# Linear attention, top-two expert routing, convolution and feed-forward layers over 2048 tokens

A Trainium2 kernel in Tile, and a series of changes to it. Each change is traced through the code, then its result is given.

The kernel takes 2048 tokens as four blocks of 512 and first runs `attention0` on all four, with `interleaved` advancing the generator chains one `yield` at a time. A router then picks two of eight experts per token, gives every token-choice pair a slot in tiles of 256, and 23 `expert` chains gather their tokens from `x1`, apply the fetched weights and store into the DRAM tile `ys`. Four `rest_of_block` chains, one step apart, gather the two expert rows per token and run convolution, four linear attention layers, a feed-forward layer and the gated layers of `last`. Matrix products go to one-bank `ps` tiles in PSUM, and the vector and scalar engines empty them into SBUF pools with fixed slot counts per tag. Tile generates all semaphores, and a slot passes to the next tile of its tag once every access to the earlier tile is done.

## The inputs

The reference program's inputs, by name, type and shape:

~~~text
L0_attn_x: float32 [8, 256, 128]
L0_attn_W_q: float32 [128, 128]
L0_attn_W_k: float32 [128, 128]
L0_attn_W_v: float32 [128, 128]
L0_ffn_Wr1: float32 [128, 64]
L0_ffn_br1: float32 [64]
L0_ffn_ln_scale: float32 [64]
L0_ffn_ln_bias: float32 [64]
L0_ffn_Wr2: float32 [64, 8]
L0_ffn_br2: float32 [8]
L0_ffn_W1: float32 [8, 128, 1024]
L0_ffn_b1: float32 [8, 1024]
L0_ffn_W2: float32 [8, 512, 128]
L0_ffn_b2: float32 [8, 128]
L1_attn_conv1_w: float32 [512, 1, 5]
L1_attn_conv1_b: float32 [512]
L1_attn_conv2_w: float32 [128, 4, 5]
L1_attn_conv2_b: float32 [128]
L1_attn_ln0_g: float32 [128]
L1_attn_ln0_b: float32 [128]
L1_attn_Wq: float32 [4, 128, 128]
L1_attn_bq: float32 [4, 128]
L1_attn_Wk: float32 [4, 128, 128]
L1_attn_bk: float32 [4, 128]
L1_attn_Wv: float32 [4, 128, 128]
L1_attn_bv: float32 [4, 128]
L1_attn_lnA_g: float32 [4, 128]
L1_attn_lnA_b: float32 [4, 128]
L1_attn_W1: float32 [128, 512]
L1_attn_b1: float32 [512]
L1_attn_W2: float32 [512, 128]
L1_attn_b2: float32 [128]
L1_attn_ln2_g: float32 [128]
L1_attn_ln2_b: float32 [128]
L1_ffn_w1_w: float32 [512, 128]
L1_ffn_w1_s: float32 [512]
L1_ffn_w2_w: float32 [512, 128]
L1_ffn_w2_s: float32 [512]
L1_ffn_h1_w: float32 [512, 512]
L1_ffn_h1_s: float32 [512]
L1_ffn_h2_w: float32 [512, 512]
L1_ffn_h2_s: float32 [512]
L1_ffn_w3_w: float32 [128, 512]
L1_ffn_w3_s: float32 [128]
~~~

## The kernel

This version passes the check below.

~~~python
from contextlib import ExitStack
import numpy as np
import concourse.bass as bass
import concourse.tile as tile
from concourse import mybir
from concourse._compat import with_exitstack
from concourse.masks import make_identity
F32 = mybir.dt.float32
I32 = mybir.dt.int32
AF = mybir.ActivationFunctionType
ALU = mybir.AluOpType
AX = mybir.AxisListType
PSUM = bass.MemoryType.PSUM
P = 128
B, N, D = 8, 256, 128
T = B * N
NB = 4
TB = T // NB
NT = TB // P
BB = TB // N
E, F = 8, 512
FC = F // P
R = 64
L, NH = 4, 16
HD = D // NH
J, KW = 4, 5
PADN = N + KW - 1
CG = 32
NG = D // CG
SHIFT = 0.21
K = 2
TS = 256
SH = TS // P
NTT = T // P
NX = (K * T + E * (TS - 1)) // TS
SLOTS = NX * TS
WP = {"w1": (0, 2 * F), "w2": (2 * F, 2 * F + FC * D)}
WP["b1"] = (WP["w2"][1], WP["w2"][1] + 2 * FC)
WP["b2"] = (WP["b1"][1], WP["b1"][1] + D)
WPACK = WP["b2"][1]
HALVES = np.concatenate([np.arange(0, D, 2), np.arange(1, D, 2)])
_COLS = [
    ("conv1_b", NG), ("conv2_b", 1),
    ("bq", L), ("bk", L), ("ln0_g", 1), ("ln0_b", 1), ("lnA_g", L), ("lnA_b", L), ("fb1", FC), ("fb2", 1), ("w1_s", FC), ("w2_s", FC), ("h1_s", FC), ("h2_s", FC), ("w3_s", 1),
]
_ROWS = [
    ("br1", R), ("br2", E), ("bv", L * D), ("ln2_g", D), ("ln2_b", D),
]
_TABS = [
    ("cosT", N), ("sinT", N), ("cos", NT * D), ("ssin", NT * D), ("rot", D), ("turned", 1), ("heads", D), ("head", NH), ("rev", E),
    ("before", P), ("iota", P), ("token", NTT), ("later", E * NTT), ("full", E * T // TS),
]
def _offsets(spec):
    at, found = 0, {}
    for name, n in spec:
        found[name] = (at, at + n)
        at += n
    return found, at
COLS, N_COLS = _offsets(_COLS)
ROWS, N_ROWS = _offsets(_ROWS)
TABS, N_TABS = _offsets(_TABS)
def _tables():
    inv = np.float32(1.0) / np.float32(10000.0) ** (np.arange(0, D, 2, dtype=np.float32) / np.float32(D))
    freqs = np.repeat(np.arange(N, dtype=np.float32)[:, None] * inv[None, :], 2, axis=-1).astype(np.float32)
    cos, sin = np.cos(freqs)[:, HALVES], np.sin(freqs)[:, HALVES]
    ssin = sin * np.where(np.arange(D) < D // 2, -1.0, 1.0).astype(np.float32)
    rot = np.zeros((D, D), np.float32)
    even = np.arange(D // 2)
    rot[even + D // 2, even] = -1.0
    rot[even, even + D // 2] = 1.0
    head = (HALVES[:, None] // HD == np.arange(NH)[None, :]).astype(np.float32)
    heads = np.repeat(head, HD, axis=1) / np.float32(N)
    def every(a):
        return np.tile(np.asarray(a, np.float32), (P, 1))
    def by_token(a):
        return np.tile(a.reshape(N // P, P, D).transpose(1, 0, 2).reshape(P, -1), (1, BB))
    parts = {
        "turned": SHIFT * rot.sum(axis=0)[:, None],
        "cosT": cos.T, "sinT": sin.T, "cos": by_token(cos), "ssin": by_token(ssin), "rot": rot, "heads": heads,
        "head": head / np.float32(N), "rev": every(np.arange(E, 0, -1)),
        "before": np.triu(np.ones((P, P)), 1), "iota": every(np.arange(P)),
        "token": np.arange(NTT)[None, :] * P + np.arange(P)[:, None],
        "later": every(np.tile(np.arange(NTT) > 0, E)), "full": every(np.tile(np.arange(T // TS) * TS / N, E)),
    }
    tabs = np.concatenate([parts[n] for n, _ in _TABS], axis=1).astype(np.float32)
    return np.ascontiguousarray(tabs)
@with_exitstack
def tile_network(ctx: ExitStack, tc: tile.TileContext, a: dict, out: bass.AP):
    nc = tc.nc
    const = ctx.enter_context(tc.tile_pool(name="const", bufs=1))
    stream = ctx.enter_context(tc.tile_pool(name="stream", bufs=12))
    feat = ctx.enter_context(tc.tile_pool(name="feat", bufs=7))
    hidp = ctx.enter_context(tc.tile_pool(name="hid", bufs=5))
    small = ctx.enter_context(tc.tile_pool(name="small", bufs=6))
    psp = ctx.enter_context(tc.tile_pool(name="ps", bufs=8, space=PSUM))
    first = ctx.enter_context(ExitStack())
    once = first.enter_context(tc.tile_pool(name="once", bufs=1))
    expp = first.enter_context(tc.tile_pool(name="experts", bufs=4))
    dram = ctx.enter_context(tc.tile_pool(name="dram", bufs=1, space=bass.MemoryType.DRAM))
    tmpp = first.enter_context(tc.tile_pool(name="tmp", bufs=10))
    def res():
        return stream.tile([P, NT, D], F32, tag="res", name="res")
    def featT():
        return feat.tile([P, TB], F32, tag="featT", name="featT")
    def hidden():
        return hidp.tile([P, J * BB * PADN], F32, tag="hid", name="hid")
    def tmp():
        return tmpp.tile([P, TB], F32, tag="tmp", name="tmp")
    def ps():
        return psp.tile([P, TB], F32, tag="ps", name="ps")
    def by_tile(ap, n=NT):
        return ap.rearrange("p (i d) -> p i d", i=n)
    def load(shape, src, tag, pool=const):
        t = pool.tile(shape, F32, tag=tag, name=tag)
        nc.gpsimd.dma_start(out=t, in_=src)
        return t
    def interleaved(chains, apart=0):
        chains = list(chains)
        results, going = [None] * len(chains), list(range(len(chains)))
        turn = 0
        while going:
            turn += 1
            for i in list(going):
                if turn <= i * apart:
                    continue
                try:
                    next(chains[i])
                except StopIteration as end:
                    results[i] = end.value
                    going.remove(i)
        return results
    ident = const.tile([P, P], F32, tag="ident", name="ident")
    make_identity(nc, ident)
    ones = const.tile([P, P], F32, tag="ones", name="ones")
    nc.gpsimd.memset(ones, 1.0 / N)
    shifts = const.tile([P, P], F32, tag="shifts", name="shifts")
    nc.gpsimd.memset(shifts, SHIFT)
    minus_half = const.tile([P, NT], F32, tag="minus_half", name="minus_half")
    nc.gpsimd.memset(minus_half, -0.5)
    xs = []
    for blk in range(NB):
        x = res()
        nc.sync.dma_start(
            out=x, in_=a["x"][blk * TB : (blk + 1) * TB, :].rearrange("(i p) d -> p i d", p=P)
        )
        xs.append(x)
    wqkv = load([P, 3 * D], a["wqkv"], "wqkv", once)
    wr1 = load([P, R], a["Wr1"], "wr1", once)
    wr2 = load([R, E], a["Wr2"], "wr2", once)
    lnr = load([R, 2], a["lnr"], "lnr", once)
    cols = load([P, N_COLS], a["cols"], "cols")
    rows = load([P, N_ROWS], a["rows"].partition_broadcast(P), "rows")
    tabs = load([P, N_TABS], a["tabs"], "tabs")
    wq = load([P, L, D], a["Wq"].rearrange("l d c -> d l c"), "wq")
    wk = load([P, L, D], a["Wk"].rearrange("l d c -> d l c"), "wk")
    wv = load([P, L, D], a["Wv"].rearrange("l d c -> d l c"), "wv")
    fw1 = load([P, F], a["fW1"], "fw1")
    fw2 = load([P, FC, D], a["fW2"].rearrange("(c p) d -> p c d", p=P), "fw2")
    g1 = load([P, F], a["w1T"], "g1")
    g2 = load([P, F], a["w2T"], "g2")
    gh1 = load([P, FC, F], a["h1T"].rearrange("(c p) o -> p c o", p=P), "gh1")
    gh2 = load([P, FC, F], a["h2T"].rearrange("(c p) o -> p c o", p=P), "gh2")
    g3 = load([P, FC, D], a["w3T"].rearrange("(c p) o -> p c o", p=P), "g3")
    def col(name, i=0):
        at = COLS[name][0] + i
        return cols[:, at : at + 1]
    def row(name, i=0, n=None):
        at, end = ROWS[name]
        n = n or end - at
        return rows[:, at + i * n : at + (i + 1) * n]
    def tab(name):
        return tabs[:, TABS[name][0] : TABS[name][1]]
    taps1 = load([P, KW, J * CG], a["taps1"].rearrange("p (k m) -> p k m", k=KW), "taps1")
    taps2 = load([P, NG, KW, CG], a["taps2"].rearrange("p (g k c) -> p g k c", g=NG, k=KW), "taps2")
    def rsqrt(src, n, op, scalar):
        v = small.tile([P, n], F32, tag=f"rs_v{n}", name="rs_v")
        nc.vector.tensor_scalar(v, src, scalar, None, op)
        half = small.tile([P, n], I32, tag=f"rs_i{n}", name="rs_i")
        nc.vector.tensor_single_scalar(half, v.bitcast(I32), 1, ALU.logical_shift_right)
        y = small.tile([P, n], F32, tag=f"rs_y{n}", name="rs_y")
        nc.vector.tensor_scalar(y.bitcast(I32), half, -1.0, float(0x5F3759DF), ALU.mult, ALU.add)
        nc.vector.tensor_scalar(v, v, -0.5, None, ALU.mult)
        t = small.tile([P, n], F32, tag=f"rs_t{n}", name="rs_t")
        for _ in range(3):
            nc.vector.tensor_mul(t, y, v)
            nc.vector.tensor_mul(t, t, y)
            nc.vector.scalar_tensor_tensor(y, t, 1.5, y, ALU.add, ALU.mult)
        return y
    def layernorm(dst, src, eps):
        width = src.shape[-1]
        stats = small.tile([P, NT, 6], F32, tag="stats", name="stats")
        mv = small.tile([P, NT, 2], F32, tag="mv", name="mv")
        for i in range(NT):
            nc.vector.bn_stats(stats[:, i, :], src[:, i, :])
            nc.vector.bn_aggr(mv[:, i, :], stats[:, i, :])
        rstd = rsqrt(mv[:, :, 1], NT, ALU.add, eps)
        for i in range(NT):
            nc.vector.tensor_scalar(
                dst[:, i, :], src[:, i, :], mv[:, i, 0:1], rstd[:, i : i + 1], ALU.subtract, ALU.mult
            )
    def normalised(dst, src, eps):
        mv = small.tile([P, NT, 2], F32, tag="mv", name="mv")
        stats = small.tile([P, NT, 6], F32, tag="stats", name="stats")
        for i in range(NT):
            nc.vector.bn_stats(stats[:, i, :], src[:, i, :])
            nc.vector.bn_aggr(mv[:, i, :], stats[:, i, :])
        rstd = small.tile([P, NT], F32, tag="rstd", name="rstd")
        nc.gpsimd.tensor_scalar_add(rstd, mv[:, :, 1], eps)
        nc.gpsimd.tensor_tensor(rstd, rstd, minus_half, ALU.pow)
        shift = small.tile([P, NT], F32, tag="shift", name="shift")
        nc.vector.scalar_tensor_tensor(shift, mv[:, :, 0], -1.0, rstd, ALU.mult, ALU.mult)
        for i in range(NT):
            nc.scalar.activation(
                dst[:, i, :], src[:, i, :], AF.Identity, bias=shift[:, i : i + 1], scale=rstd[:, i : i + 1]
            )
        return dst
    def transposed(src):
        p = ps()
        for i in range(NT):
            nc.tensor.transpose(p[:, i * P : (i + 1) * P], src[:, i, :], ident)
        return p
    def to_feat(src):
        p = transposed(src)
        t = featT()
        nc.scalar.copy(t, p)
        return t
    def scaled_feat(n, g, b):
        t = featT()
        nc.scalar.activation(t, transposed(n), AF.Identity, bias=b, scale=g)
        return t
    def to_tokens(srcT):
        p = ps()
        for i in range(NT):
            nc.tensor.transpose(p[:, i * P : (i + 1) * P], srcT[:, i * P : (i + 1) * P], ident)
        return by_tile(p)
    def dense(w, src, n_in=1):
        p = ps()
        for c in range(n_in):
            nc.tensor.matmul(p, lhsT=w(c), rhs=src(c), start=(c == 0), stop=(c == n_in - 1))
        return p
    def attention0(x):
        xT = to_feat(x)
        yield
        qkv = hidden()[:, : NT * 3 * D].rearrange("p (i s d) -> p i s d", i=NT, s=3)
        sums = small.tile([P, NT, 2], F32, tag="sums", name="sums")
        for i in range(NT):
            p = ps()
            nc.tensor.matmul(p[:, : 3 * D], lhsT=xT[:, i * P : (i + 1) * P], rhs=wqkv, start=True, stop=True)
            nc.scalar.copy(qkv[:, i].rearrange("p s d -> p (s d)"), p[:, : 3 * D])
        yield
        sq = once.tile([P, NT, 2, D], F32, tag="sq", name="sq", bufs=2)
        for i in range(NT):
            nc.vector.tensor_mul(sq[:, i], qkv[:, i, 0:2, :], qkv[:, i, 0:2, :])
        nc.vector.tensor_reduce(sums, sq, AX.X, ALU.add)
        rn = rsqrt(sums.rearrange("p i s -> p (i s)"), 2 * NT, ALU.max, 1e-24)
        yield
        kv = by_tile(tmp())
        for i in range(NT):
            nc.vector.scalar_tensor_tensor(
                kv[:, i, :], qkv[:, i, 1, :], rn[:, 2 * i + 1 : 2 * i + 2], qkv[:, i, 2, :], ALU.mult, ALU.mult
            )
        feats = ps()
        tiles = NT // BB
        for b in range(BB):
            for i in range(tiles):
                nc.tensor.matmul(
                    feats[:, b * D : (b + 1) * D], lhsT=ones, rhs=kv[:, b * tiles + i, :],
                    start=(i == 0), stop=(i == tiles - 1),
                )
        yield
        s = by_tile(tmp())
        for i in range(NT):
            b = i // tiles
            nc.vector.scalar_tensor_tensor(
                s[:, i, :], qkv[:, i, 0, :], rn[:, 2 * i : 2 * i + 1], feats[:, b * D : (b + 1) * D], ALU.mult, ALU.mult
            )
        nc.vector.tensor_add(s, s, x)
        y = res()
        layernorm(y, s, 1e-5)
        return y
    xs = interleaved(attention0(x) for x in xs)
    x1 = dram.tile([T, D], F32, tag="x1", name="x1")
    for blk in range(NB):
        nc.sync.dma_start(out=x1[blk * TB : (blk + 1) * TB, :].rearrange("(i p) d -> p i d", p=P), in_=xs[blk])
    logits = once.tile([P, NB * NT, E], F32, tag="logits", name="logits")
    xTs = [to_feat(x) for x in xs]
    def router(blk):
        p = ps()[:, : NT * R].rearrange("p (i r) -> p i r", i=NT)
        for i in range(NT):
            nc.tensor.matmul(p[:, i, :], lhsT=xTs[blk][:, i * P : (i + 1) * P], rhs=wr1, start=True, stop=True)
        h = tmp()[:, : NT * R].rearrange("p (i r) -> p i r", i=NT)
        nc.vector.tensor_add(h, p, row("br1").unsqueeze(1).to_broadcast([P, NT, R]))
        yield
        hn = tmp()[:, : NT * R].rearrange("p (i r) -> p i r", i=NT)
        layernorm(hn, h, 1e-6)
        yield
        pT = ps()
        for i in range(NT):
            nc.tensor.transpose(pT[:R, i * P : (i + 1) * P], hn[:, i, :], ident)
        hT = tmp()
        nc.scalar.activation(hT[:R, :], pT[:R, :], AF.Gelu_apprx_tanh, bias=lnr[:, 1:2], scale=lnr[:, 0:1])
        yield
        pl = ps()[:, : NT * E].rearrange("p (i e) -> p i e", i=NT)
        for i in range(NT):
            nc.tensor.matmul(pl[:, i, :], lhsT=hT[:R, i * P : (i + 1) * P], rhs=wr2, start=True, stop=True)
        nc.vector.tensor_add(
            logits[:, blk * NT : (blk + 1) * NT, :], pl, row("br2").unsqueeze(1).to_broadcast([P, NT, E])
        )
    interleaved(router(blk) for blk in range(NB))
    wide = [P, NTT, E]
    def every(name):
        return once.tile(wide, F32, tag=name, name=name)
    def each(name):
        return once.tile([P, NTT], F32, tag=name, name=name)
    def spread(v):
        return v.unsqueeze(2).to_broadcast(wide)
    probs, key, rest = every("probs"), every("key"), every("rest")
    tops = once.tile([P, K, NTT, E], F32, tag="tops", name="tops")
    top1, top2 = tops[:, 0], tops[:, 1]
    m0, km, den = each("m0"), each("km"), each("den")
    share = [const.tile([P, NTT], F32, tag=f"share{k}", name=f"share{k}") for k in range(K)]
    m1, m2 = share
    rev = tab("rev").unsqueeze(1).to_broadcast(wide)
    nc.vector.tensor_reduce(m0, logits, AX.X, ALU.max)
    nc.vector.tensor_sub(probs, logits, spread(m0))
    nc.scalar.activation(probs, probs, AF.Exp)
    nc.vector.tensor_reduce(den, probs, AX.X, ALU.add)
    nc.vector.reciprocal(den, den)
    nc.vector.tensor_mul(probs, probs, spread(den))
    def top(dst, best, src):
        nc.vector.tensor_reduce(best, src, AX.X, ALU.max)
        nc.vector.tensor_tensor(key, src, spread(best), ALU.is_equal)
        nc.vector.tensor_mul(key, key, rev)
        nc.vector.tensor_reduce(km, key, AX.X, ALU.max)
        nc.vector.tensor_tensor(dst, key, spread(km), ALU.is_equal)
    top(top1, m1, probs)
    nc.vector.scalar_tensor_tensor(rest, top1, -2.0, probs, ALU.mult, ALU.add)
    top(top2, m2, rest)
    taken = once.tile([P, E, NTT], F32, tag="taken", name="taken")
    nc.vector.tensor_add(taken, top1.rearrange("p i e -> p e i"), top2.rearrange("p i e -> p e i"))
    upto = once.tile([P, E, NTT], F32, tag="upto", name="upto")
    nc.vector.tensor_tensor_scan(
        upto.rearrange("p e i -> p (e i)"), tab("later"), taken.rearrange("p e i -> p (e i)"), 0.0, ALU.mult, ALU.add
    )
    per_lane = upto[:, :, NTT - 1]
    pc = ps()
    nc.tensor.matmul(pc[:, 0:E], lhsT=ones, rhs=per_lane, start=True, stop=True)
    nc.tensor.matmul(pc[:, E : 2 * E], lhsT=tab("before"), rhs=per_lane, start=True, stop=True)
    def few(name, n=E, dt=F32):
        return once.tile([P, n], dt, tag=name, name=name)
    over = once.tile([P, E, T // TS], F32, tag="over", name="over")
    nc.vector.tensor_tensor(
        over, tab("full").rearrange("p (e j) -> p e j", e=E), pc[:, 0:E].unsqueeze(2).to_broadcast([P, E, T // TS]), ALU.is_lt
    )
    ntile, end, base = few("ntile"), few("end"), few("base")
    nc.vector.tensor_reduce(ntile, over, AX.X, ALU.add)
    nc.vector.tensor_tensor_scan(end, tab("later")[:, 1:2].to_broadcast([P, E]), ntile, 0.0, ALU.mult, ALU.add)
    nc.vector.tensor_sub(base, end, ntile)
    nc.vector.tensor_scalar(base, base, float(TS), -1.0, ALU.mult, ALU.add)
    nc.vector.tensor_add(base, base, pc[:, E : 2 * E])
    nc.vector.tensor_add(upto, upto, base.unsqueeze(2).to_broadcast([P, E, NTT]))
    at = once.tile([P, K, NTT, E], F32, tag="at", name="at")
    nc.vector.tensor_mul(at, tops, upto.rearrange("p e i -> p i e").unsqueeze(1).to_broadcast([P, K, NTT, E]))
    slot = once.tile([P, K, NTT], F32, tag="slot", name="slot")
    nc.vector.tensor_reduce(slot, at, AX.X, ALU.add)
    slots = const.tile([P, K, NTT], I32, tag="slots", name="slots")
    nc.vector.tensor_copy(slots, slot)
    ended = once.tile([P, NX, E], F32, tag="ended", name="ended")
    nc.vector.tensor_tensor(
        ended, end.unsqueeze(1).to_broadcast([P, NX, E]), tab("iota")[:, :NX].unsqueeze(2).to_broadcast([P, NX, E]), ALU.is_le
    )
    owner, owners = few("owner", NX), few("owners", NX, I32)
    nc.vector.tensor_reduce(owner, ended, AX.X, ALU.add)
    nc.vector.tensor_scalar_min(owners, owner, float(E - 1))
    F16 = mybir.dt.float16
    KN = K * NTT
    NC = SLOTS // P
    lo, hi = few("lo", KN, I32), few("hi", KN, I32)
    flat = slots.rearrange("p k i -> p (k i)")
    nc.vector.tensor_single_scalar(lo, flat, P - 1, ALU.bitwise_and)
    nc.vector.tensor_single_scalar(hi, flat, P.bit_length() - 1, ALU.logical_shift_right)
    oh_lo = hidden()[:, : KN * P // 2].bitcast(F16).rearrange("p (n s) -> p n s", n=KN)
    oh_hi = once.tile([P, KN, NC], F16, tag="oh_hi", name="oh_hi")
    token = tab("token").unsqueeze(2)
    pt = ps()
    step = NTT // 2
    for c in range(0, KN, step):
        nc.vector.tensor_tensor(
            oh_hi[:, c : c + step], hi[:, c : c + step].unsqueeze(2).to_broadcast([P, step, NC]),
            tab("iota")[:, :NC].unsqueeze(1).to_broadcast([P, step, NC]), ALU.is_equal,
        )
        nc.vector.tensor_tensor(
            oh_lo[:, c : c + step], lo[:, c : c + step].unsqueeze(2).to_broadcast([P, step, P]),
            tab("iota").unsqueeze(1).to_broadcast([P, step, P]), ALU.is_equal,
        )
        i = c % NTT
        nc.gpsimd.tensor_mul(
            oh_hi[:, c : c + step], oh_hi[:, c : c + step], token[:, i : i + step].to_broadcast([P, step, NC])
        )
        for n in range(c, c + step):
            nc.tensor.matmul(pt[:, :NC], lhsT=oh_lo[:, n, :], rhs=oh_hi[:, n, :], start=(n == 0), stop=(n == KN - 1))
    source = const.tile([P, NC], I32, tag="source", name="source")
    nc.vector.tensor_copy(source, pt[:, :NC])
    nc.vector.tensor_add(den, m1, m2)
    nc.vector.reciprocal(den, den)
    nc.vector.tensor_mul(m1, m1, den)
    nc.vector.tensor_mul(m2, m2, den)
    ys = dram.tile([SLOTS, D], F32, tag="ys", name="ys")
    def fetch(t):
        e = nc.sync.value_load(owners[0:1, t : t + 1], min_val=0, max_val=E - 1)
        w = expp.tile([P, WPACK], F32, tag="w", name="w", bufs=3)
        nc.sync.dma_start(out=w, in_=a["experts"][bass.ds(e, 1)].rearrange("o p c -> (o p) c"))
        xg = expp.tile([P, SH, D], F32, tag="xg", name="xg")
        for j in range(SH):
            nc.gpsimd.indirect_dma_start(
                out=xg[:, j, :], out_offset=None, in_=x1,
                in_offset=bass.IndirectOffsetOnAxis(ap=source[:, t * SH + j : t * SH + j + 1], axis=0),
            )
        return w, xg
    def expert(t, w, xg):
        def part(name, at, n):
            return w[:, WP[name][0] + at : WP[name][0] + at + n]
        p = ps()
        for j in range(SH):
            nc.tensor.transpose(p[:, j * P : (j + 1) * P], xg[:, j, :], ident)
        xT = tmp()[:, :TS]
        nc.scalar.copy(xT, p[:, :TS])
        yield
        g = hidden()[:, : FC * TS].rearrange("p (c t) -> p c t", c=FC)
        for c in range(FC):
            p = ps()
            for half in (1, 0):
                nc.tensor.matmul(
                    p[:, half * TS : (half + 1) * TS], lhsT=part("w1", half * F + c * P, P), rhs=xT, start=True, stop=True
                )
            gl = tmp()[:, :TS]
            nc.scalar.activation(gl, p[:, TS : 2 * TS], AF.Gelu_apprx_tanh, bias=part("b1", FC + c, 1))
            nc.vector.scalar_tensor_tensor(g[:, c, :], p[:, :TS], part("b1", c, 1), gl, ALU.add, ALU.mult)
        yield
        p = ps()
        for j in range(SH):
            for c in range(FC):
                nc.tensor.matmul(
                    p[:, j * D : (j + 1) * D], lhsT=g[:, c, j * P : (j + 1) * P], rhs=part("w2", c * D, D),
                    start=(c == 0), stop=(c == FC - 1),
                )
        y = by_tile(tmp()[:, : SH * D], SH)
        nc.vector.tensor_add(
            y, p[:, : SH * D].rearrange("p (j d) -> p j d", j=SH), part("b2", 0, D).unsqueeze(1).to_broadcast([P, SH, D])
        )
        nc.sync.dma_start(out=ys[t * TS : (t + 1) * TS, :].rearrange("(j p) d -> p j d", p=P), in_=y)
    interleaved((expert(t, *fetch(t)) for t in range(NX)), apart=1)
    def finish_experts(blk):
        got = pairp.tile([P, NT, K, D], F32, tag="got", name="got")
        for i in range(NT):
            for k in range(K):
                nc.gpsimd.indirect_dma_start(
                    out=got[:, i, k, :], out_offset=None, in_=ys,
                    in_offset=bass.IndirectOffsetOnAxis(ap=slots[:, k, blk * NT + i : blk * NT + i + 1], axis=0),
                )
        s = by_tile(tmp())
        for i in range(NT):
            n = blk * NT + i
            nc.vector.scalar_tensor_tensor(s[:, i, :], got[:, i, 0, :], m1[:, n : n + 1], xs[blk][:, i, :], ALU.mult, ALU.add)
            nc.vector.scalar_tensor_tensor(s[:, i, :], got[:, i, 1, :], m2[:, n : n + 1], s[:, i, :], ALU.mult, ALU.add)
        yield
        y = normalised(res(), s, 1e-5)
        yield
        return y
    first.close()
    tmpp = ctx.enter_context(tc.tile_pool(name="tmp1", bufs=21))
    pairp = ctx.enter_context(tc.tile_pool(name="pairs", bufs=2))
    tiles = NT // BB
    per_batch = [P, BB, N]
    def by_batch(ap):
        return ap.rearrange("p (b n) -> p b n", b=BB)
    def conv(x):
        xp = tmpp.tile([P, BB, PADN], F32, tag="xp", name="xp", bufs=4)
        h1 = hidden().rearrange("p (g b n) -> p g b n", g=NG, b=BB)
        for t in (xp, h1):
            nc.vector.memset(t[..., 0:2], 0.0)
            nc.vector.memset(t[..., N + 2 : N + 4], 0.0)
        nc.scalar.copy(xp[:, :, 2 : N + 2], by_batch(transposed(x)))
        yield
        pg = [ps() for _ in range(NG)]
        for k in range(KW):
            for g in range(NG):
                rows = slice(g * CG, (g + 1) * CG)
                nc.tensor.matmul(
                    pg[g], lhsT=taps1[rows, k, :], rhs=xp[rows, :, k : k + N],
                    start=(k == 0), stop=(k == KW - 1), tile_position=(g * CG, 0),
                )
        for g in range(NG):
            nc.scalar.activation(h1[:, g, :, 2 : N + 2], by_batch(pg[g]), AF.Gelu, bias=col("conv1_b", g))
        yield
        p = ps()
        for k in range(KW):
            for g in range(NG):
                nc.tensor.matmul(
                    p[g * CG : (g + 1) * CG, :], lhsT=taps2[:, g, k, :], rhs=h1[:, g, :, k : k + N],
                    start=(k == 0), stop=(k == KW - 1), tile_position=(0, g * CG),
                )
        sT = tmp()
        nc.vector.scalar_tensor_tensor(by_batch(sT), by_batch(p), col("conv2_b"), xp[:, :, 2 : N + 2], ALU.add, ALU.add)
        yield
        n = normalised(by_tile(tmp()), to_tokens(sT), 1e-12)
        yield
        return scaled_feat(n, col("ln0_g"), col("ln0_b"))
    cosT = tab("cosT").unsqueeze(1).to_broadcast(per_batch)
    sinT = tab("sinT").unsqueeze(1).to_broadcast(per_batch)
    HD2 = D // 2
    def linear_attention(l, hT):
        pk = dense(lambda _: wk[:, l, :], lambda _: hT)
        kT = tmp()
        ksum = small.tile([P, BB], F32, tag="ksum", name="ksum")
        for b in range(BB):
            at = slice(b * N, (b + 1) * N)
            nc.scalar.activation(kT[:, at], pk[:, at], AF.Gelu, bias=col("bk", l), accum_out=ksum[:, b : b + 1])
        pv = ps()
        for i in range(NT):
            nc.tensor.matmul(
                pv[:, i * D : (i + 1) * D], lhsT=hT[:, i * P : (i + 1) * P], rhs=wv[:, l, :], start=True, stop=True
            )
        v = by_tile(tmp())
        nc.vector.tensor_add(v, by_tile(pv), row("bv", l, D).unsqueeze(1).to_broadcast([P, NT, D]))
        q = tmp()
        nc.scalar.activation(q, dense(lambda _: wq[:, l, :], lambda _: hT), AF.Gelu, bias=col("bq", l))
        means = small.tile([P, BB, NH], F32, tag="means", name="means")
        nc.vector.scalar_tensor_tensor(
            means, ksum.unsqueeze(2).to_broadcast([P, BB, NH]), SHIFT * N,
            tab("head").unsqueeze(1).to_broadcast([P, BB, NH]), ALU.add, ALU.mult,
        )
        yield
        kp = by_tile(ps())
        for i in range(NT):
            nc.tensor.transpose(kp[:, i, :], kT[:, i * P : (i + 1) * P], ident)
        kr, ks = by_tile(tmp()), by_tile(tmp())
        nc.vector.scalar_tensor_tensor(kr, kp, SHIFT, by_tile(tab("cos")), ALU.add, ALU.mult)
        for mine, other in ((slice(0, HD2), slice(HD2, D)), (slice(HD2, D), slice(0, HD2))):
            nc.vector.scalar_tensor_tensor(
                ks[:, :, mine], kp[:, :, other], SHIFT, by_tile(tab("ssin"))[:, :, mine], ALU.add, ALU.mult
            )
        nc.vector.tensor_add(kr, kr, ks)
        yield
        qr, qs = tmp(), tmp()
        pq = dense(lambda _: tab("rot"), lambda _: q)
        nc.vector.scalar_tensor_tensor(by_batch(qr), by_batch(q), SHIFT, cosT, ALU.add, ALU.mult)
        nc.vector.scalar_tensor_tensor(by_batch(qs), by_batch(pq), tab("turned"), sinT, ALU.add, ALU.mult)
        nc.vector.tensor_add(qr, qr, qs)
        pkv = ps()
        for b in range(BB):
            for i in range(tiles):
                t = b * tiles + i
                nc.tensor.matmul(
                    pkv[:, b * D : (b + 1) * D], lhsT=kr[:, t, :], rhs=v[:, t, :], start=(i == 0), stop=(i == tiles - 1)
                )
        kvh = tmpp.tile([P, BB, D], F32, tag="kvh", name="kvh", bufs=4)
        nc.vector.tensor_mul(
            kvh, pkv[:, : BB * D].rearrange("p (b d) -> p b d", b=BB),
            tab("heads").unsqueeze(1).to_broadcast([P, BB, D]),
        )
        pd, pr, po = ps(), ps(), ps()
        nc.tensor.matmul(
            pd[:, : NT * NH], lhsT=shifts, rhs=means.unsqueeze(2).to_broadcast([P, BB, tiles, NH]), start=True, stop=False
        )
        for i in range(NT):
            nc.tensor.matmul(
                pd[:, i * NH : (i + 1) * NH], lhsT=q[:, i * P : (i + 1) * P], rhs=means[:, i // tiles, :],
                start=False, stop=(i == NT - 1),
            )
        z = small.tile([P, NT * NH], F32, tag="z", name="z")
        nc.vector.tensor_scalar_add(z, pd[:, : NT * NH], 1e-6)
        nc.vector.reciprocal(z, z)
        yield
        for i in range(NT):
            nc.tensor.matmul(
                po[:, i * P : (i + 1) * P], lhsT=qr[:, i * P : (i + 1) * P], rhs=kvh[:, i // tiles, :],
                start=True, stop=True,
            )
        s = tmp()
        nc.vector.tensor_mul(
            s.rearrange("p (h d) -> p h d", d=HD), po.rearrange("p (h d) -> p h d", d=HD),
            z.unsqueeze(2).to_broadcast([P, NT * NH, HD]),
        )
        for i in range(NT):
            nc.tensor.transpose(pr[:, i * P : (i + 1) * P], hT[:, i * P : (i + 1) * P], ident)
        nc.vector.tensor_add(s, pr, s)
        yield
        s = by_tile(s)
        n = normalised(s, s, 1e-12)
        yield
        return scaled_feat(n, col("lnA_g", l), col("lnA_b", l))
    def ffn(hT, x):
        f = hidden()[:, : FC * TB].rearrange("p (c t) -> p c t", c=FC)
        for c in range(FC):
            p = dense(lambda _: fw1[:, c * P : (c + 1) * P], lambda _: hT)
            nc.scalar.activation(f[:, c, :], p, AF.Gelu, bias=col("fb1", c))
        xb = by_tile(tmp())
        nc.gpsimd.tensor_add(xb, x, row("ln2_b").unsqueeze(1).to_broadcast([P, NT, D]))
        yield
        p = dense(lambda c: fw2[:, c, :], lambda c: f[:, c, :], FC)
        sT = tmp()
        nc.vector.scalar_tensor_tensor(sT, p, col("fb2"), hT, ALU.add, ALU.add)
        yield
        n = normalised(by_tile(tmp()), to_tokens(sT), 1e-12)
        nc.vector.tensor_mul(n, n, row("ln2_g").unsqueeze(1).to_broadcast([P, NT, D]))
        nc.vector.tensor_add(n, n, xb)
        yield
        n = normalised(n, n, 1e-5)
        yield
        return to_feat(n)
    def gated(xT):
        h = hidden()[:, : FC * TB].rearrange("p (c t) -> p c t", c=FC)
        for c in range(FC):
            p1 = dense(lambda _: g1[:, c * P : (c + 1) * P], lambda _: xT)
            p2 = dense(lambda _: g2[:, c * P : (c + 1) * P], lambda _: xT)
            t = tmp()
            nc.scalar.activation(t, p1, AF.Silu, scale=col("w1_s", c))
            nc.vector.scalar_tensor_tensor(h[:, c, :], p2, col("w2_s", c), t, ALU.mult, ALU.mult)
        return h
    def deeper(h, w, scale):
        o = hidden()[:, : FC * TB].rearrange("p (c t) -> p c t", c=FC)
        for c in range(FC):
            p = dense(lambda i: w[:, i, c * P : (c + 1) * P], lambda i: h[:, i, :], FC)
            nc.scalar.activation(o[:, c, :], p, AF.Gelu, scale=col(scale, c))
        return o
    def last(blk, xT):
        h = gated(xT)
        h = deeper(h, gh1, "h1_s")
        h = deeper(h, gh2, "h2_s")
        sT = tmp()
        nc.vector.scalar_tensor_tensor(
            sT, dense(lambda c: g3[:, c, :], lambda c: h[:, c, :], FC), col("w3_s"), xT, ALU.mult, ALU.add
        )
        y = normalised(res(), to_tokens(sT), 1e-5)
        nc.sync.dma_start(
            out=out[blk * TB : (blk + 1) * TB, :].rearrange("(i p) d -> p i d", p=P), in_=y
        )
    def rest_of_block(blk):
        x = yield from finish_experts(blk)
        hT = yield from conv(x)
        yield
        for l in range(L):
            hT = yield from linear_attention(l, hT)
            yield
        xT = yield from ffn(hT, x)
        last(blk, xT)
    interleaved((rest_of_block(blk) for blk in range(NB)), apart=1)
def _laid_out(v):
    def by_col(x):
        return x.reshape(-1, P).T
    def by_group(x):
        return np.moveaxis(x, (2, 1), (0, 1)).reshape(P, -1)
    cols = {
        "conv1_b": by_group(v["L1_attn_conv1_b"].reshape(NG, CG, J)),
        "conv2_b": v["L1_attn_conv2_b"].reshape(P, 1),
        "bq": by_col(v["L1_attn_bq"][:, HALVES]), "bk": by_col(v["L1_attn_bk"][:, HALVES]),
        "ln0_g": by_col(v["L1_attn_ln0_g"]), "ln0_b": by_col(v["L1_attn_ln0_b"]),
        "lnA_g": by_col(v["L1_attn_lnA_g"]), "lnA_b": by_col(v["L1_attn_lnA_b"]),
        "fb1": by_col(v["L1_attn_b1"]), "fb2": by_col(v["L1_attn_b2"]),
        "w1_s": by_col(v["L1_ffn_w1_s"]), "w2_s": by_col(v["L1_ffn_w2_s"]), "h1_s": by_col(v["L1_ffn_h1_s"]),
        "h2_s": by_col(v["L1_ffn_h2_s"]), "w3_s": by_col(v["L1_ffn_w3_s"]),
    }
    experts = np.concatenate(
        [
            v["L0_ffn_W1"],
            v["L0_ffn_W2"].reshape(E, FC, P, D).transpose(0, 2, 1, 3).reshape(E, P, FC * D),
            v["L0_ffn_b1"].reshape(E, 2 * FC, P).transpose(0, 2, 1),
            np.repeat(v["L0_ffn_b2"][:, None, :], P, axis=1),
        ],
        axis=2,
    )
    rows = {
        "br1": v["L0_ffn_br1"], "br2": v["L0_ffn_br2"], "bv": v["L1_attn_bv"],
        "ln2_g": v["L1_attn_ln2_g"], "ln2_b": v["L1_attn_ln2_b"],
    }
    c = np.arange(CG)
    taps1 = np.zeros((NG, CG, KW, J, CG), np.float32)
    taps1[:, c, :, :, c] = v["L1_attn_conv1_w"].reshape(NG, CG, J, KW).transpose(1, 0, 3, 2)
    taps2 = np.zeros((J, CG, NG, KW, CG), np.float32)
    taps2[:, c, :, :, c] = v["L1_attn_conv2_w"].reshape(NG, CG, J, KW).transpose(1, 2, 0, 3)
    return {
        "taps1": taps1.reshape(P, -1), "taps2": taps2.reshape(P, -1),
        "x": v["L0_attn_x"].reshape(T, D),
        "wqkv": np.concatenate([v["L0_attn_W_q"].T, v["L0_attn_W_k"].T, v["L0_attn_W_v"].T], axis=1),
        "Wr1": v["L0_ffn_Wr1"], "Wr2": v["L0_ffn_Wr2"],
        "lnr": np.stack([v["L0_ffn_ln_scale"], v["L0_ffn_ln_bias"]], axis=1),
        "cols": np.concatenate([cols[n] for n, _ in _COLS], axis=1),
        "rows": np.concatenate([rows[n].reshape(-1) for n, _ in _ROWS]),
        "tabs": _tables(), "experts": experts,
        "Wq": v["L1_attn_Wq"][:, :, HALVES], "Wk": v["L1_attn_Wk"][:, :, HALVES], "Wv": v["L1_attn_Wv"],
        "fW1": v["L1_attn_W1"], "fW2": v["L1_attn_W2"],
        "w1T": v["L1_ffn_w1_w"].T, "w2T": v["L1_ffn_w2_w"].T, "h1T": v["L1_ffn_h1_w"].T,
        "h2T": v["L1_ffn_h2_w"].T, "w3T": v["L1_ffn_w3_w"].T,
    }
def kernel(**inputs):
    import concourse.bacc as _bacc
    from concourse.bass_utils import run_bass_kernel_spmd as _run
    nc = _bacc.Bacc("TRN2", target_bir_lowering=False, num_devices=1)
    arrays, aps = {}, {}
    for name, x in _laid_out({n: np.asarray(x) for n, x in inputs.items()}).items():
        x = np.ascontiguousarray(x)
        arrays[f"in_{name}_dram"] = x
        aps[name] = nc.dram_tensor(f"in_{name}_dram", x.shape, mybir.dt.from_np(x.dtype), kind="ExternalInput").ap()
    out = nc.dram_tensor("out_0_dram", (T, D), F32, kind="ExternalOutput").ap()
    with tile.TileContext(nc) as tc:
        tile_network(tc, aps, out)
    r = _run(nc, [arrays], core_ids=[0])
    return r.results[0]["out_0_dram"].reshape(B, N, D)
~~~

## The check

Each version is built for the chip and then run in the instruction-level simulator with its race detector on. The run must end, and the outputs must be finite and agree with the reference within bounds. A version can fail by a data race (a PSUM bank conflict among them), a semaphore race, a deadlock, NaN or inf, wrong values, a read of memory that it has not written, or a refusal by the build. The simulator fills memory that was never written with NaN and refuses most reads of bytes that still belong to an earlier tile. Tile gives a tile its slot at its first write; tiles of one tag take their slots in the order in which the code first writes them, while other ready work may be reordered; a deadlock over slots is found when the kernel is built.

## Change 1, to the kernel above

~~~diff
--- before.py
+++ after.py
@@ -107,7 +107,7 @@
     def tmp():
         return tmpp.tile([P, TB], F32, tag="tmp", name="tmp")
     def ps():
-        return psp.tile([P, TB], F32, tag="ps", name="ps")
+        return psp.tile([P, TB], F32, tag="ps", name="ps", bufs=6)
     def by_tile(ap, n=NT):
         return ap.rearrange("p (i d) -> p i d", i=n)
     def load(shape, src, tag, pool=const):
@@ -233,8 +233,8 @@
         for i in range(NT):
             nc.tensor.transpose(p[:, i * P : (i + 1) * P], srcT[:, i * P : (i + 1) * P], ident)
         return by_tile(p)
-    def dense(w, src, n_in=1):
-        p = ps()
+    def dense(w, src, n_in=1, tag="ps"):
+        p = psp.tile([P, TB], F32, tag=tag, name="ps", bufs=2 if tag == "psl" else 6)
         for c in range(n_in):
             nc.tensor.matmul(p, lhsT=w(c), rhs=src(c), start=(c == 0), stop=(c == n_in - 1))
         return p
~~~

The change caps the `ps` tag at six PSUM buffers and lets `dense` allocate its own tile, with a `tag` argument that still defaults to `"ps"`. Two things are to be checked: whether six `ps` slots cover the tiles that `attention0` (`feats`) and `conv` (`pg`) hold at once, and whether `dense` and `ps()` draw on one slot set that stays within the eight banks.

`feats = ps()` is the only PSUM tile written before a `yield` and read after it: turn four of the four `attention0` chains writes four of them, and turn five reads each in the `scalar_tensor_tensor` that fills `s`. The sixteen projection tiles `p` come earlier in the code and are emptied by `nc.scalar.copy` into `qkv`, while `kv` and `s` are `tmp` tiles. No other `ps` tile stands between the fourth `feats` and its reader. In `conv` the four `pg` tiles are read by four `activation` calls in the same step, and every other chain has read each `ps` tile that it wrote before it yields. Four are needed at once, and six slots cover them.

Every call of `dense` leaves `tag` at `"ps"`, so its `bufs` expression gives 6, which is also what `ps()` gives. Both draw on one pool, one tag and one set of six slots. A `[P, TB]` F32 tile is 512 × 4 = 2048 bytes, one bank on the Trainium skill's PSUM page. `psl` is never allocated, so six of eight banks are taken.

Verdict: it passes the check.

Result: the version passed the check.

## Change 2, to the kernel above

This one passes the check and is taken as given; a later change starts from it.

~~~diff
--- before.py
+++ after.py
@@ -405,7 +405,8 @@
     nc.vector.reciprocal(den, den)
     nc.vector.tensor_mul(m1, m1, den)
     nc.vector.tensor_mul(m2, m2, den)
-    ys = dram.tile([SLOTS, D], F32, tag="ys", name="ys")
+    ys = dram.tile([K * T + SLOTS, D], F32, tag="ys", name="ys")
+    scattered = []
     def fetch(t):
         e = nc.sync.value_load(owners[0:1, t : t + 1], min_val=0, max_val=E - 1)
         w = expp.tile([P, WPACK], F32, tag="w", name="w", bufs=3)
~~~

## Change 3, to the kernel above

~~~diff
--- before.py
+++ after.py
@@ -468,7 +468,7 @@
         yield
         return y
     first.close()
-    tmpp = ctx.enter_context(tc.tile_pool(name="tmp1", bufs=21))
+    tmpp = ctx.enter_context(tc.tile_pool(name="tmp1", bufs=14))
     pairp = ctx.enter_context(tc.tile_pool(name="pairs", bufs=2))
     tiles = NT // BB
     per_batch = [P, BB, N]
~~~

The change lowers the buffer count of the pool `tmp1` from 21 to 14, leaving `xp` and `kvh` with their own four buffers. Two things are to be checked: whether the `kT`, `v`, `q`, `kr`, `ks` tiles of four staggered `linear_attention` chains fit fourteen `tmp` slots in first-write order, and whether `xb` in `ffn` is released without waiting on a later `tmp` tile.

In one `linear_attention` call `kT`, `v` and `q` are live at the first `yield`. At the second it is `v`, `q` and `kr`, since the transposes have read `kT` and the add has read `ks`; after that `qr` alone, then `s` at two yields. The most inside a step is five, at the first write of `qs` beside `v`, `q`, `kr` and `qr`. With `apart=1` the chains stand on consecutive steps. The fullest point has chain 2 at that `qs`, chains 0 and 1 with one `s` each, and chain 3 with `kT`, `v` and `q`: 5 + 2 + 3 = 10. First writes follow code order, so ten of fourteen slots suffice.

`xb` is read by `nc.vector.tensor_add(n, n, xb)`, which needs `sT` and `n`, two later `tmp` tiles of the same chain. Its release does wait on later tiles. By then the trailing chains, four steps behind or fewer, are past their `qs`, and all four chains together hold five `tmp` tiles or fewer. `sT` and `n` find free slots, and the wait ends.

Verdict: it passes the check.

Result: the version passed the check.

## Change 4, to the kernel above

~~~diff
--- before.py
+++ after.py
@@ -107,7 +107,7 @@
     def tmp():
         return tmpp.tile([P, TB], F32, tag="tmp", name="tmp")
     def ps():
-        return psp.tile([P, TB], F32, tag="ps", name="ps")
+        return psp.tile([P, TB], F32, tag="ps", name="ps", bufs=6)
     def by_tile(ap, n=NT):
         return ap.rearrange("p (i d) -> p i d", i=n)
     def load(shape, src, tag, pool=const):
~~~

The change caps the `ps` tag at six PSUM buffers instead of the pool's eight, for every caller of `ps()`. Two things are to be checked: whether the four `feats` tiles that `attention0` keeps across a `yield` leave enough `ps` slots for the work that releases them, and whether `conv`'s four `pg` tiles can be held together beside the other chains' `ps` tiles.

Turn two of `attention0` writes four `p` tiles per chain and copies each into `qkv`; all sixteen precede the first `feats` in the code. Turn four writes four `feats`, which leaves two of six slots. Turn five empties them: `scalar_tensor_tensor` reads `qkv`, `rn` and `feats` and writes `s`, a `tmp` tile, and `kv` with `s` make eight tiles for ten slots. None of this needs a `ps` tile. The next one is in `to_feat(x)` for `xTs`, after turn five. The four tiles can be held across the `yield` and are released.

In `linear_attention`, `pr` and `po` are created before a `yield` but first written after it, so they hold no slot there. Every other `ps` tile of the four `rest_of_block` chains is written and read within one step. When a chain reaches `pg`, the other chains' `ps` tiles have all their readers earlier in the code. At the first write of `pg[3]` only three tiles are unread, and the `activation` calls write `h1`, whose slot its memsets already took. Four of six slots are in use.

Verdict: it passes the check.

Result: the version passed the check.

## Change 5, on top of change 2

~~~diff
--- before.py
+++ after.py
@@ -48,7 +48,7 @@
 ]
 _TABS = [
     ("cosT", N), ("sinT", N), ("cos", NT * D), ("ssin", NT * D), ("rot", D), ("turned", 1), ("heads", D), ("head", NH), ("rev", E),
-    ("before", P), ("iota", P), ("token", NTT), ("later", E * NTT), ("full", E * T // TS),
+    ("before", P), ("iota", P), ("token", K * NTT), ("spare", SLOTS // P), ("later", E * NTT), ("full", E * T // TS),
 ]
 def _offsets(spec):
     at, found = 0, {}
@@ -79,7 +79,8 @@
         "cosT": cos.T, "sinT": sin.T, "cos": by_token(cos), "ssin": by_token(ssin), "rot": rot, "heads": heads,
         "head": head / np.float32(N), "rev": every(np.arange(E, 0, -1)),
         "before": np.triu(np.ones((P, P)), 1), "iota": every(np.arange(P)),
-        "token": np.arange(NTT)[None, :] * P + np.arange(P)[:, None],
+        "token": np.concatenate([s * (np.arange(NTT)[None, :] * P + np.arange(P)[:, None] + 1) for s in (1, -1)], axis=1),
+        "spare": K * T + np.arange(SLOTS).reshape(-1, P).T,
         "later": every(np.tile(np.arange(NTT) > 0, E)), "full": every(np.tile(np.arange(T // TS) * TS / N, E)),
     }
     tabs = np.concatenate([parts[n] for n, _ in _TABS], axis=1).astype(np.float32)
@@ -393,14 +394,22 @@
             oh_lo[:, c : c + step], lo[:, c : c + step].unsqueeze(2).to_broadcast([P, step, P]),
             tab("iota").unsqueeze(1).to_broadcast([P, step, P]), ALU.is_equal,
         )
-        i = c % NTT
         nc.gpsimd.tensor_mul(
-            oh_hi[:, c : c + step], oh_hi[:, c : c + step], token[:, i : i + step].to_broadcast([P, step, NC])
+            oh_hi[:, c : c + step], oh_hi[:, c : c + step], token[:, c : c + step].to_broadcast([P, step, NC])
         )
         for n in range(c, c + step):
             nc.tensor.matmul(pt[:, :NC], lhsT=oh_lo[:, n, :], rhs=oh_hi[:, n, :], start=(n == 0), stop=(n == KN - 1))
     source = const.tile([P, NC], I32, tag="source", name="source")
-    nc.vector.tensor_copy(source, pt[:, :NC])
+    size = few("size", NC)
+    nc.vector.tensor_scalar(size, pt[:, :NC], -1.0, -1.0, ALU.mult, ALU.add)
+    nc.vector.scalar_tensor_tensor(size, pt[:, :NC], 1.0, size, ALU.subtract, ALU.max)
+    nc.vector.tensor_scalar_max(source, size, 0.0)
+    kth, spare = few("kth", NC), few("spare", NC)
+    nc.vector.tensor_scalar(kth, pt[:, :NC], 0.0, float(T), ALU.is_lt, ALU.mult)
+    nc.vector.scalar_tensor_tensor(spare, pt[:, :NC], 0.0, tab("spare"), ALU.is_equal, ALU.mult)
+    nc.vector.tensor_add(kth, kth, spare)
+    dest = const.tile([P, NC], I32, tag="dest", name="dest")
+    nc.vector.tensor_add(dest, kth, source)
     nc.vector.tensor_add(den, m1, m2)
     nc.vector.reciprocal(den, den)
     nc.vector.tensor_mul(m1, m1, den)
@@ -449,16 +458,20 @@
         nc.vector.tensor_add(
             y, p[:, : SH * D].rearrange("p (j d) -> p j d", j=SH), part("b2", 0, D).unsqueeze(1).to_broadcast([P, SH, D])
         )
-        nc.sync.dma_start(out=ys[t * TS : (t + 1) * TS, :].rearrange("(j p) d -> p j d", p=P), in_=y)
+        for j in range(SH):
+            put = nc.gpsimd.indirect_dma_start(
+                out=ys, out_offset=bass.IndirectOffsetOnAxis(ap=dest[:, t * SH + j : t * SH + j + 1], axis=0),
+                in_=y[:, j, :], in_offset=None,
+            )
+            for other in scattered:
+                tc.declare_no_dep(put.ins, other.ins, reason="disjoint rows")
+            scattered.append(put)
     interleaved((expert(t, *fetch(t)) for t in range(NX)), apart=1)
     def finish_experts(blk):
         got = pairp.tile([P, NT, K, D], F32, tag="got", name="got")
-        for i in range(NT):
-            for k in range(K):
-                nc.gpsimd.indirect_dma_start(
-                    out=got[:, i, k, :], out_offset=None, in_=ys,
-                    in_offset=bass.IndirectOffsetOnAxis(ap=slots[:, k, blk * NT + i : blk * NT + i + 1], axis=0),
-                )
+        for k in range(K):
+            at = k * T + blk * TB
+            nc.sync.dma_start(out=got[:, :, k, :], in_=ys[at : at + TB, :].rearrange("(i p) d -> p i d", p=P))
         s = by_tile(tmp())
         for i in range(NT):
             n = blk * NT + i
~~~

The change encodes each slot's token and choice as a signed number, scatters expert outputs to token-ordered rows of `ys` through `dest`, and loads `got` with plain DMAs. Two things are to be checked: whether `dest` gives each slot its own row and covers all `K * T` rows read, and whether each `got` load waits for every `put` despite `declare_no_dep` among them.

`pt` holds token + 1 for a first choice, its negative for a second choice, and 0 for a slot without a token; F16 holds integers up to 2048 exactly. `size` is the larger of `pt` - 1 and -`pt` - 1, which is the token, or -1 for an empty slot, and `source` raises that to 0. `kth` is 2048 where `pt` is below 0, and `spare` is 4096 plus the slot where it is 0. `dest` is thus token, 2048 + token, or 4096 + slot. Each pair has one slot, so no row repeats, rows 0 to 4095 are all covered, and the largest, 4096 + 5887 = 9983, fits 9984 rows.

`declare_no_dep` receives only pairs of `put` instructions, 46 in all, whose rows are disjoint. Each `put` names the whole of `ys` as `out`, and each `got` load reads 512 rows inside it. No call exempts such a pair, so every `put` has likely landed before a load reads its rows. Row `k * T + blk * TB + i * 128 + p` then lands in `got[p, i, k]`, the place its weight expects.

Verdict: it passes the check.

Result: the version passed the check.

## Change 6, on top of change 5

~~~diff
--- before.py
+++ after.py
@@ -458,20 +458,16 @@
         nc.vector.tensor_add(
             y, p[:, : SH * D].rearrange("p (j d) -> p j d", j=SH), part("b2", 0, D).unsqueeze(1).to_broadcast([P, SH, D])
         )
-        for j in range(SH):
-            put = nc.gpsimd.indirect_dma_start(
-                out=ys, out_offset=bass.IndirectOffsetOnAxis(ap=dest[:, t * SH + j : t * SH + j + 1], axis=0),
-                in_=y[:, j, :], in_offset=None,
-            )
-            for other in scattered:
-                tc.declare_no_dep(put.ins, other.ins, reason="disjoint rows")
-            scattered.append(put)
+        nc.sync.dma_start(out=ys[t * TS : (t + 1) * TS, :].rearrange("(j p) d -> p j d", p=P), in_=y)
     interleaved((expert(t, *fetch(t)) for t in range(NX)), apart=1)
     def finish_experts(blk):
         got = pairp.tile([P, NT, K, D], F32, tag="got", name="got")
-        for k in range(K):
-            at = k * T + blk * TB
-            nc.sync.dma_start(out=got[:, :, k, :], in_=ys[at : at + TB, :].rearrange("(i p) d -> p i d", p=P))
+        for i in range(NT):
+            for k in range(K):
+                nc.gpsimd.indirect_dma_start(
+                    out=got[:, i, k, :], out_offset=None, in_=ys,
+                    in_offset=bass.IndirectOffsetOnAxis(ap=slots[:, k, blk * NT + i : blk * NT + i + 1], axis=0),
+                )
         s = by_tile(tmp())
         for i in range(NT):
             n = blk * NT + i
~~~

The change returns `expert` to slot-ordered stores into `ys` and `finish_experts` to gathers through `slots`, leaving the signed token encoding, `dest` and `scattered` in place. Two things are to be checked: whether `source` decoded from the signed `pt` still names the token of each slot that `slots` addresses, and whether every gathered row of the larger `ys` is stored before its gather.

`lo` and `hi` are taken from `slots`, so `pt` at lane p, column c belongs to slot 128c + p and holds plus or minus token + 1, or 0. The larger of `pt` - 1 and -`pt` - 1 is the token for either sign; an empty slot gives -1, which `tensor_scalar_max` turns into 0. `fetch` gathers with columns `t * SH + j`, so lane p of part j is slot 256t + 128j + p, and the store `"(j p) d -> p j d"` puts its result in that same row. `source` names the right token for each used slot, and an empty slot computes token 0 into a row that no index names.

The 23 stores of 256 rows fill rows 0 to 5887. Experts start on multiples of 256 and need 23 tiles or fewer together, so every value in `slots` is below 5888. Each gather reads `in_=ys` as a whole and stands behind the stores in the code, so Tile makes it wait for all of them. `dest` is written and never read, and `scattered` stays empty.

Verdict: it passes the check.

Result: the version passed the check.

## Change 7, on top of change 1

~~~diff
--- before.py
+++ after.py
@@ -90,7 +90,7 @@
     const = ctx.enter_context(tc.tile_pool(name="const", bufs=1))
     stream = ctx.enter_context(tc.tile_pool(name="stream", bufs=12))
     feat = ctx.enter_context(tc.tile_pool(name="feat", bufs=7))
-    hidp = ctx.enter_context(tc.tile_pool(name="hid", bufs=5))
+    hidp = ctx.enter_context(tc.tile_pool(name="hid", bufs=3))
     small = ctx.enter_context(tc.tile_pool(name="small", bufs=6))
     psp = ctx.enter_context(tc.tile_pool(name="ps", bufs=8, space=PSUM))
     first = ctx.enter_context(ExitStack())
@@ -468,7 +468,7 @@
         yield
         return y
     first.close()
-    tmpp = ctx.enter_context(tc.tile_pool(name="tmp1", bufs=21))
+    tmpp = ctx.enter_context(tc.tile_pool(name="tmp1", bufs=14))
     pairp = ctx.enter_context(tc.tile_pool(name="pairs", bufs=2))
     tiles = NT // BB
     per_batch = [P, BB, N]
@@ -610,27 +610,29 @@
         yield
         return to_feat(n)
     def gated(xT):
-        h = hidden()[:, : FC * TB].rearrange("p (c t) -> p c t", c=FC)
+        h = hidp.tile([P, J * BB * PADN], F32, tag='hl', name='hl',bufs=3)[:, : FC * TB].rearrange("p (c t) -> p c t", c=FC)
         for c in range(FC):
-            p1 = dense(lambda _: g1[:, c * P : (c + 1) * P], lambda _: xT)
-            p2 = dense(lambda _: g2[:, c * P : (c + 1) * P], lambda _: xT)
-            t = tmp()
+            p1 = dense(lambda _: g1[:, c * P : (c + 1) * P], lambda _: xT, tag='psl')
+            p2 = dense(lambda _: g2[:, c * P : (c + 1) * P], lambda _: xT, tag='psl')
+            t = tmpp.tile([P, TB], F32, tag='tl', name='tl', bufs=4)
             nc.scalar.activation(t, p1, AF.Silu, scale=col("w1_s", c))
             nc.vector.scalar_tensor_tensor(h[:, c, :], p2, col("w2_s", c), t, ALU.mult, ALU.mult)
+            yield
         return h
     def deeper(h, w, scale):
-        o = hidden()[:, : FC * TB].rearrange("p (c t) -> p c t", c=FC)
+        o = hidp.tile([P, J * BB * PADN], F32, tag='hl', name='hl',bufs=3)[:, : FC * TB].rearrange("p (c t) -> p c t", c=FC)
         for c in range(FC):
-            p = dense(lambda i: w[:, i, c * P : (c + 1) * P], lambda i: h[:, i, :], FC)
+            p = dense(lambda i: w[:, i, c * P : (c + 1) * P], lambda i: h[:, i, :], FC, tag='psl')
             nc.scalar.activation(o[:, c, :], p, AF.Gelu, scale=col(scale, c))
+            yield
         return o
     def last(blk, xT):
-        h = gated(xT)
-        h = deeper(h, gh1, "h1_s")
-        h = deeper(h, gh2, "h2_s")
-        sT = tmp()
+        h = yield from gated(xT)
+        h = yield from deeper(h, gh1, "h1_s")
+        h = yield from deeper(h, gh2, "h2_s")
+        sT = tmpp.tile([P, TB], F32, tag='tl', name='tl', bufs=4)
         nc.vector.scalar_tensor_tensor(
-            sT, dense(lambda c: g3[:, c, :], lambda c: h[:, c, :], FC), col("w3_s"), xT, ALU.mult, ALU.add
+            sT, dense(lambda c: g3[:, c, :], lambda c: h[:, c, :], FC, tag='psl'), col("w3_s"), xT, ALU.mult, ALU.add
         )
         y = normalised(res(), to_tokens(sT), 1e-5)
         nc.sync.dma_start(
@@ -644,8 +646,9 @@
             hT = yield from linear_attention(l, hT)
             yield
         xT = yield from ffn(hT, x)
-        last(blk, xT)
-    interleaved((rest_of_block(blk) for blk in range(NB)), apart=1)
+        return xT
+    xTs = interleaved((rest_of_block(blk) for blk in range(NB)), apart=3)
+    interleaved((last(blk, xTs[blk]) for blk in range(NB)), apart=12)
 def _laid_out(v):
     def by_col(x):
         return x.reshape(-1, P).T
~~~

The change cuts `hid` to three buffers and `tmp1` to fourteen, gives `last` its own `hl`, `tl` and `psl` tags, and runs it as a separate interleaved phase. Two things are to be checked: whether the four `qkv` tiles of `attention0` can pass through three `hid` slots given the first-write order of `tmp`, and whether three `hl` slots suffice at `apart=12`.

Turn two of `attention0` writes one `qkv` per chain, four `hid` tiles for three slots. A `qkv` keeps a reader until turn five, where `s` is formed from `qkv[:, i, 0, :]`. `kv` and `s` share the `tmp` tag, and the code writes four `kv` in turn four and four `s` in turn five, so the first `s` must follow the fourth `kv`. That `kv` reads the fourth `qkv`. The circle closes: the fourth `qkv` waits for a `hid` slot, the slot for an `s`, that `s` for the fourth `kv`, and that `kv` for the fourth `qkv`.

The `ps` slots jam with it. The fourth chain's four `p` tiles are filled, but `nc.scalar.copy` cannot empty them into a `qkv` without a slot. The `feats` of chains 0 and 1 wait for their `s`. That is six of six, so chain 2's `feats` matmul gets none.

`last` has thirteen steps, and at `apart=12` a chain starts just after its predecessor's thirteenth. One chain holds two `hl` tiles, so three suffice; the build stops at the earlier circle.

Verdict: it deadlocks.

Result: the version deadlocked.

~~~text
DeadlockException: Deadlock detected!
Tile hid_211 (needed by I-215, InstTensorCopy from kernel.py::249) is waiting for a slot of tag 'hid' (without tag= or offset=, a tile's tag is its name) of pool 'hid' (bufs=3); all of that tag's slots are held by hid_169, hid_183, hid_197.
Tile ps_342 (needed by I-343, InstMatmult from kernel.py::266) is waiting for a slot of tag 'ps' (without tag= or offset=, a tile's tag is its name) of pool 'ps' (bufs=6); all of that tag's slots are held by ps_213, ps_216, ps_219, ps_222, ps_322, ps_332.
If the tiles on a line above must be live at the same time, raise bufs= for their tag or give some of them another tag.
  line 709, in kernel: with tile.TileContext(nc) as tc:
~~~

## Change 8, to the kernel above

~~~diff
--- before.py
+++ after.py
@@ -617,17 +617,19 @@
             t = tmp()
             nc.scalar.activation(t, p1, AF.Silu, scale=col("w1_s", c))
             nc.vector.scalar_tensor_tensor(h[:, c, :], p2, col("w2_s", c), t, ALU.mult, ALU.mult)
+            yield
         return h
     def deeper(h, w, scale):
         o = hidden()[:, : FC * TB].rearrange("p (c t) -> p c t", c=FC)
         for c in range(FC):
             p = dense(lambda i: w[:, i, c * P : (c + 1) * P], lambda i: h[:, i, :], FC)
             nc.scalar.activation(o[:, c, :], p, AF.Gelu, scale=col(scale, c))
+            yield
         return o
     def last(blk, xT):
-        h = gated(xT)
-        h = deeper(h, gh1, "h1_s")
-        h = deeper(h, gh2, "h2_s")
+        h = yield from gated(xT)
+        h = yield from deeper(h, gh1, "h1_s")
+        h = yield from deeper(h, gh2, "h2_s")
         sT = tmp()
         nc.vector.scalar_tensor_tensor(
             sT, dense(lambda c: g3[:, c, :], lambda c: h[:, c, :], FC), col("w3_s"), xT, ALU.mult, ALU.add
@@ -644,8 +646,9 @@
             hT = yield from linear_attention(l, hT)
             yield
         xT = yield from ffn(hT, x)
-        last(blk, xT)
-    interleaved((rest_of_block(blk) for blk in range(NB)), apart=1)
+        return xT
+    xTs = interleaved((rest_of_block(blk) for blk in range(NB)), apart=1)
+    interleaved((last(blk, xTs[blk]) for blk in range(NB)), apart=3 * FC)
 def _laid_out(v):
     def by_col(x):
         return x.reshape(-1, P).T
~~~

The change makes `gated`, `deeper` and `last` generators and runs `last` for all blocks in a second `interleaved` call after every `rest_of_block` has returned its `xT`. Two things are to be checked: whether the finished `xT` tiles and the remaining chains' `hT` tiles fit seven `featT` slots, and whether `apart=3 * FC` keeps the live `hidden()` tiles within five.

In `linear_attention` the old `hT` is last read by the transposes into `pr`, two steps before `scaled_feat` writes the next one. In `ffn` the last read of `hT` is in `sT`, three steps before `to_feat(n)` writes `xT`. A chain therefore has one `featT` tile live at a time. `results[i] = end.value` keeps each `xT` for the second phase, so four chains hold four of seven slots, and the router's tiles were read long before.

`gated` yields four times and each `deeper` four times, so `last` has thirteen steps. With `apart` 12, chain i starts in turn 12i + 1, just after chain i - 1 has run its thirteenth step in that turn. The tile of `gated` is read in steps 5 to 8, that of the first `deeper` in 9 to 12, and that of the second in step 13. Two `hidden()` tiles are live at once, out of five. `interleaved` calls `next` until `StopIteration`, so all four chains reach the `dma_start` into `out`, and 4 × 512 rows are stored.

Verdict: it passes the check.

Result: the version passed the check.
